# A change to a kernel

A Trainium2 kernel in raw Bass. Each change is traced through the code before it is run; then its result is given, and at the end why.

## The inputs

From the reference program:

~~~python
kernel_name = 'mk_sandwich_d1_jaxref_r8_130b8c'
~~~

The reference program's inputs, by name, type and shape:

~~~text
L0_attn_x: float32 [16, 512, 128]
L0_attn_Wq: float32 [128, 128]
L0_attn_bq: float32 [128]
L0_attn_Wk: float32 [128, 128]
L0_attn_bk: float32 [128]
L0_attn_Wv: float32 [128, 128]
L0_attn_bv: float32 [128]
L0_attn_Wp: float32 [128, 128]
L0_attn_bp: float32 [128]
L0_ffn_gate_w: float32 [128, 16]
L0_ffn_gate_b: float32 [16]
L0_ffn_w1: float32 [16, 128, 176]
L0_ffn_b1: float32 [16, 176]
L0_ffn_w3: float32 [16, 128, 176]
L0_ffn_b3: float32 [16, 176]
L0_ffn_w2: float32 [16, 176, 128]
L0_ffn_b2: float32 [16, 128]
L0_ffn_sw1: float32 [128, 352]
L0_ffn_sb1: float32 [352]
L0_ffn_sw3: float32 [128, 352]
L0_ffn_sb3: float32 [352]
L0_ffn_sw2: float32 [352, 128]
L0_ffn_sb2: float32 [128]
~~~

## The kernel

This version passes the check below. Parts that the changes do not touch are left out, as marked.

~~~python
from contextlib import ExitStack
import numpy as np
import concourse.bass as bass
from concourse import mybir
F32 = mybir.dt.float32
BF16 = mybir.dt.bfloat16
U32 = mybir.dt.uint32
I32 = mybir.dt.int32
ALU = mybir.AluOpType
ACT = mybir.ActivationFunctionType
AX = mybir.AxisListType
P = 128
NT = 4
NH, HS = 16, 8
HG = 4
NG = NH // HG
NPART = 3
ROWS = NPART * NPART * HS
SROWS = ROWS + NPART
TOPK = 2
ROW = P + 5
EVEN = 112
CAP = 72 * P
BG = 4
ROUND = 4
NEG = -1e30
EPS = 1e-5
FILL = 12
FIRST_FILL = 12
TAIL_FILL = 40
def free_ap(ap, dims, offset=0):
    return bass.AP(ap.tensor, ap.offset + offset, [list(ap.ap[0])] + [list(d) for d in dims])
class Steps:
    def __init__(self, sem, per):
        self.sem, self.per, self.k, self.base = sem, per, 0, 0
    def round(self, n):
        self.base, self.k = n * self.per, 0
    def did(self, instruction):
        self.k += 1
        instruction.then_inc(self.sem, 1)
    def value(self):
        return self.base + self.k
    def closed(self):
        assert self.k == self.per, (self.k, self.per)
def wait(eng, sem, value):
    if isinstance(value, int) and value <= 0:
        return
    eng.wait_ge(sem, value)
# ... lines 49 to 53 left out
FOLDED = 3 * NPART
LN_STEPS = 2 * NT
C_STEPS = LN_STEPS
Z_STEPS = LN_STEPS
ORDER = (
# ... lines 59 to 68 left out
START = (
# ... lines 70 to 75 left out
DRAIN = (
# ... lines 77 to 80 left out
OFFSET = dict(stats=4, rstd=4, normal=4, X=3, Q=3, cos=3, sin=3, R=3, T=3, second=3, third=3, V=1, p=1, M=1, N=1, O=1, s=0, v=0,
              mask=0, heads=0, Y=-1, W=-1, zstats=-1, zrstd=-1, Z=-1, residual=-1, rstats=-1, rrstd=-1, rnormal=-1,
              rX=-1, rL=-1, choose=-1, rexp=-1, chosen=-1, K=-2, place=-2, U=-2, G=-2, H=-2, D=-2, d=-2, fill=-1)
FIRST, LAST = -1, 0
GROUPED = ("s", "v", "mask", "heads")
WIDE_STEPS = ("V", "X", "Q", "Y", "W", "T", "p", "rX", "rL", "U")
MISC_STEPS = ("heads", "M", "K")
SCORE_STEPS = dict(s=1, D=1)
class Step:
    def __init__(self, what, offset, group, n):
        self.what, self.offset, self.group, self.n = what, offset, group, n
def schedule(text):
    steps = []
    for word in text.split():
        name, _, moved = word.partition("@")
        what = name.rstrip("0123456789.")
        at = [int(d) for d in name[len(what):].split(".") if d]
        group = at.pop(0) if what in GROUPED else 0
        steps.append(Step(what, int(moved) if moved else OFFSET[what], group, at[0] if at else 0))
    return steps
class Ring:
    def __init__(self, B, uses, buffers):
        self.users, self.at, self.buffers = [], {}, buffers
        for i in range(FIRST, B + LAST + 1):
            for step in steps_at(i, B):
                for part in range(uses(step)):
                    if 0 <= i + step.offset < B:
                        self.at[self.key(i + step.offset, step, part)] = len(self.users)
                        self.users.append((step, i + step.offset, part))
    def key(self, b, step, part):
        return b, step.what, step.group, step.n, part
    def buffer(self, b, step, part=0):
        return self.at[self.key(b, step, part)] % self.buffers
    def before(self, b, step, part=0):
        n = self.at[self.key(b, step, part)] - self.buffers
        return self.users[n] if n >= 0 else None
FRONT, STEPS, REST = schedule(START), schedule(ORDER), schedule(DRAIN)
CLOSING = schedule(ORDER.replace(" d1@-1 ", " ").replace(" d2@-1 ", " ").replace(" Z@0 ", " ").replace(" residual@0 ", " d1@-1 ")
                   .replace(" H1@-1 ", " d2@-1 "))
def steps_at(i, B):
    return FRONT if i < 0 else STEPS if i < B - 1 else CLOSING if i < B else REST
GATE = next(s for s in STEPS if s.what == "rL")
UPS = sorted((s for s in STEPS if s.what == "U"), key=lambda s: s.n)
def program(nc, x, Wq, bq, Wk, bk, Wv, bv, Wp, bp, gate_w, gate_b, w1, b1, w3, b3, w2, b2,
            sw1, sb1, sw3, sb3, sw2, sb2, cos, sin, out):
    B, T, C = x.shape
    E, _, INTER = w1.shape
    HALF = INTER // 2
    CH = [(c, min(P, sw1.shape[1] - c)) for c in range(0, sw1.shape[1], P)]
    NCH = len(CH)
    TS = B * NT * TOPK
    NBLK = -(-(TS + E) // BG) * BG
    NK = NT * TOPK
    SPARE = NBLK - TS
    WIDE_RING = Ring(B, lambda step: int(step.what in WIDE_STEPS), 2)
    SCORE_RING = Ring(B, lambda step: SCORE_STEPS.get(step.what, 0), 2)
    MISC_RING = Ring(B, lambda step: int(step.what in MISC_STEPS), 1)
    assert T == NT * P and C == P and B % 2 == 0
    SCALE = 1.0 / float(np.sqrt(HS))
    ctx = ExitStack()
    with ctx:
        def sb(name, shape, dt=F32):
            return ctx.enter_context(nc.sbuf_tensor(name, shape, dt))
        def sem(name):
            return ctx.enter_context(nc.semaphore(name))
        x1 = nc.dram_tensor("x1_scratch", [B, P, NT * C], F32, kind="Internal").ap()
        shared_d = nc.dram_tensor("shared_scratch", [B, P, NT * C], F32, kind="Internal").ap()
        sorted_d = nc.dram_tensor("sorted_scratch", [E * CAP + SPARE * P, ROW], F32, kind="Internal").ap()
        token_d = nc.dram_tensor("token_scratch", [(TS + 2 * 2 * SPARE) * P, C], F32, kind="Internal").ap()
        parts_d = [nc.dram_tensor(f"parts_scratch{n}", [2, NPART, P, T], BF16, kind="Internal").ap() for n in range(2)]
        wide = [ctx.enter_context(nc.psum_tensor(f"wide{n}", [P, 2, 512], F32)) for n in range(2)]
        score = [ctx.enter_context(nc.psum_tensor(f"score{n}", [P, 512], F32)) for n in range(2)]
        heads_ps = ctx.enter_context(nc.psum_tensor("heads_ps", [P, 512], F32))
        misc = ctx.enter_context(nc.psum_tensor("misc", [P, 512], F32))
        def view(tensor, dtype, dims, offset=0):
            flat = tensor[:].rearrange("p " + " ".join("abcd"[:len(tensor.shape) - 1]) + " -> p ("
                                       + " ".join("abcd"[:len(tensor.shape) - 1]) + ")") if len(tensor.shape) > 2 else tensor[:]
            if flat.dtype != dtype:
                flat = flat.bitcast(dtype)
            steps = [int(np.prod(dims[n + 1:])) for n in range(len(dims))]
            return free_ap(flat, [[a, b] for a, b in zip(steps, dims)], offset)
# ... lines 162 to 198 left out
        VEXT = NT * NH * 32
# ... lines 200 to 270 left out
        N_SHUFFLE = 2 * NPART * 16
        N_W = 10 * 16
# ... lines 273 to 276 left out
        def iterations(eng, body):
            for i in range(FIRST, B + LAST + 1):
                body(i)
        def exists(i, offset):
            return 0 <= i + offset < B
# ... lines 282 to 295 left out
        def score_free(eng, b, step, part=0):
            last = SCORE_RING.before(b, step, part)
            if last is None:
                return
            user, c, _ = last
            if user.what == "s":
                eng.wait_ge(exp_done, (c * NG + user.group) * P2_N + user.n + 1)
            else:
                eng.wait_ge(s_out_ready, c + 1)
        def misc_free(eng, b, step):
            last = MISC_RING.before(b, step)
            if last is None:
                return
            user, c, _ = last
            if user.what == "heads":
                eng.wait_ge(y_ready, c * NG + user.group + 1)
            elif user.what == "M":
                eng.wait_ge(m_ready[user.n], c + 1)
            else:
                eng.wait_ge(k_masked, c + 1)
        def gated_by_dve(b, n):
            return b * NCH + n >= (B - 1) * NCH - 2
        def apart(eng):
            eng.sem_inc(waits_passed, 1)
        def through(b, e, unit):
            return (unit // 2) * (b - e) + unit
        def until(b, e, unit):
            return (unit // 2) * (b - e)
# ... lines 324 to 340 left out
        before = sb("before", [P, P], BF16)
# ... lines 342 to 351 left out
        topi = sb("topi", [P, NT, 8], U32)
        chosen = [sb(f"chosen{n}", [P, NK + 1, E], BF16) for n in range(2)]
        zr = [sb(f"zr{n}", [P, NT, ROW]) for n in range(2)]
        hT = sb("hT", [P, T])
        place_e = sb("place_e", [P, NK, E])
        place_f = sb("place_f", [P, NK])
        places = [sb(f"places{n}", [P, NK], U32) for n in range(2)]
        n_f = sb("n_f", [E, 1])
        n_i = sb("n_i", [E, 1], I32)
# ... lines 361 to 371 left out
        s_h = [sb(f"s_h{n}", [P, T]) for n in range(2)]
        s_th = [sb(f"s_th{n}", [P, T]) for n in range(2)]
        s_g = [sb(f"s_g{n}", [P, T]) for n in range(2)]
        s_out = sb("s_out", [P, NT, P])
        z_all = view(qk4, F32, [B, NT, P], NH * T)
        x1_all = view(values, F32, [B, NT, P])
        e_x = [view(qk4, F32, [BG, ROW], E * 2 * INTER + n * BG * ROW) for n in range(ROUND)]
        e_y = [view(spread, F32, [BG, P], n * BG * P) for n in range(ROUND)]
        e_k = [sb(f"e_k{n}", [P, BG]) for n in range(ROUND)]
        e_w = [sb(f"e_w{n}", [P, BG]) for n in range(ROUND)]
        e_id = [sb(f"e_id{n}", [P, BG], U32) for n in range(ROUND)]
        e_xT = [view(xnT[1], F32, [P], n * P) for n in range(2)]
        e_th = [view(s_th[n], F32, [INTER]) for n in range(2)]
        e_s = [view(s_h[n], F32, [INTER]) for n in range(2)]
        e_a = [view(s_th[n], F32, [INTER], INTER) for n in range(2)]
        e_aT = [sb(f"e_aT{n}", [3 * P // 4, 2, P]) for n in range(2)]
        NY, LAG, NC = 4, 3, 3
        c_y = [view(front, F32, [NT, TOPK, P], n * NT * TOPK * P) for n in range(NY)]
        c_rstd = [sb(f"c_rstd{n}", [P, NT]) for n in range(NC)]
        c_nmr = [sb(f"c_nmr{n}", [P, NT]) for n in range(NC)]
        c_vareps = [sb(f"c_vareps{n}", [P, NT]) for n in range(NC)]
        c_mv = [sb(f"c_mv{n}", [P, NT, 2]) for n in range(NC)]
        f_rstd = sb("f_rstd", [P, NT])
        f_mv = sb("f_mv", [P, NT, 2])
        f_st = sb("f_st", [P, NT, 6])
        f_fw = sem("f_fw")
        sb13_halved = sem("sb13_halved")
        r_step = sem("r_step")
        r_vareps = sem("r_vareps")
        r_rstd = sem("r_rstd")
        r_normalised = sem("r_normalised")
        r_transposed = sem("r_transposed")
        r_xT_ready = sem("r_xT_ready")
        r_logits = sem("r_logits")
        r_biased = sem("r_biased")
        r_shifted = sem("r_shifted")
        r_exp = sem("r_exp")
        g_step = sem("g_step")
        r_chosen = sem("r_chosen")
        p_step = sem("p_step")
        p_total = sem("p_total")
        p_blocks = sem("p_blocks")
        p_ends = sem("p_ends")
        places_ready = sem("places_ready")
        k_ranked = sem("k_ranked")
        k_masked = sem("k_masked")
        k_step = sem("k_step")
        row_ready = sem("row_ready")
        row_numbered = sem("row_numbered")
        spare_filled = sem("spare_filled")
        carry_cleared = sem("carry_cleared")
        region_ready = sem("region_ready")
        tails_out = sem("tails_out")
        p_past = sem("p_past")
        p_experts = sem("p_experts")
        ones_filled = sem("ones_filled")
        rows_cleared = sem("rows_cleared")
        p_done = sem("p_done")
        w13_in = sem("w13_in")
        w13_first_in = sem("w13_first_in")
        w13_centred = sem("w13_centred")
        ones_set = sem("ones_set")
        w2_in = sem("w2_in")
        s_gate_up = sem("s_gate_up")
        s_gate_biased = sem("s_gate_biased")
        s_out_ready = sem("s_out_ready")
        s_stored = sem("s_stored")
        z_in = sem("z_in")
        e_step = sem("e_step")
        e_matched = sem("e_matched")
        weights_ready = sem("weights_ready")
        ids_ready = sem("ids_ready")
        d_out = [sem("d_out_even"), sem("d_out_odd")]
        s_up = sem("s_up")
        s_tanh = sem("s_tanh")
        s_up_biased = sem("s_up_biased")
        s_silu = sem("s_silu")
        s_gated = sem("s_gated")
        s_down = sem("s_down")
        e_in = [sem(f"e_in{n}") for n in range(ROUND)]
        e_transposed = sem("e_transposed")
        e_xT_ready = sem("e_xT_ready")
        e_up = sem("e_up")
        e_tanh = sem("e_tanh")
        e_silu = sem("e_silu")
        e_gated = sem("e_gated")
        e_across = sem("e_across")
        e_aT_ready = sem("e_aT_ready")
        e_down = sem("e_down")
        e_ready = sem("e_ready")
        e_stored = [sem(f"e_stored{n}") for n in range(ROUND)]
        x1_in = sem("x1_in")
        c_in = [sem(f"c_in{n}") for n in range(NY)]
        c_step = sem("c_step")
        c_summed = sem("c_summed")
        c_varied = sem("c_varied")
        c_rooted = sem("c_rooted")
        c_shift = sem("c_shift")
        c_normal = sem("c_normal")
        c_ready = sem("c_ready")
        c_stored = sem("c_stored")
        N_FW = 16 * (7 + 2 * NCH)
        N_IDENT = 10
        GROUPS = NBLK // BG
        ROUNDS = GROUPS // ROUND
        assert GROUPS % ROUND == 0 and B == 2 * (ROUNDS - 1) and (E + 1) * CAP < 1 << 24 and B * T <= CAP - P
        token_v = token_d[0:TS * P, :].rearrange("(b p t k) c -> b p (t k c)", b=B, t=NT, p=P)
        def c_sum(b):
            return wide[b % 4 // 2][:, b % 2, :].rearrange("p (t c) -> p t c", t=NT)
        def both(eng, sems, rounds, unit):
            for s in sems:
                eng.wait_ge(s, rounds // 2 * unit)
        def rounds(eng, body):
            for r in range(ROUNDS):
                for j in range(ROUND):
                    body(r, j, r == ROUNDS - 1 and j == ROUND - 1)
        @block.sync
        def _(sp):
            sp.dma_start(xt[:], x_v[0]).then_inc(x_in, 16)
            for w, s in ((wqkv[:, 0:P], Wq), (wqkv[:, P:2 * P], Wk), (wqkv[:, 2 * P:], Wv), (wp[:], Wp)):
                sp.dma_start(w, s).then_inc(weights_in, 16)
            for n, v in enumerate((bq, bk)):
                sp.dma_start(bqkv_bc[:, n * P:(n + 1) * P], row(v).to_broadcast([P, P])).then_inc(weights_in, 16)
# ... lines 495 to 509 left out
            def maxima_in(b, e, half):
                sp.wait_ge(m_ready[half], b + 1)
                for r in range(NPART):
                    sp.dma_start(q4[e][ROWS + r:ROWS + r + 1, half * NH // 2:(half + 1) * NH // 2, :],
                                 mparts[half][:, r, :]).then_inc(m_in[half], 16)
# ... lines 515 to 594 left out
            sp.wait_ge(p_done, 4)
            both(sp, d_out, B, 16 * NK)
            sp.wait_ge(spare_filled, 16)
            sp.wait_ge(tails_out, 16 * E)
            sp.wait_ge(p2_scores, B * P2_N * NG)
            def block_in(r, j):
                if r >= 1:
                    sp.wait_ge(e_ready, BG * (ROUND * (r - 1) + j + 1))
                    apart(sp)
                    sp.wait_ge(weights_ready, ROUND * (r - 1) + j + 1)
                    apart(sp)
                g = ROUND * r + j
                _, rows = nc.values_load_multi_w_load_instructions(
                    blk_row[0:1, g * BG:(g + 1) * BG], engines=(mybir.EngineType.SP,), min_val=0,
                    max_val=E * CAP + (SPARE - 1) * P, skip_runtime_bounds_check_because="counts bound them where they are made")
                for k, at in enumerate(rows):
                    sp.dma_start(e_x[j][:, k, :], sorted_d[bass.ds(at, P), :]).then_inc(e_in[j], 16)
# ... lines 612 to 628 left out
            def tokens_in(b):
                if b >= NY:
                    sp.wait_ge(c_summed, b - NY + 1)
                sp.dma_start(c_y[b % NY].rearrange("p t k c -> p (t k c)"), token_v[b]).then_inc(c_in[b % NY], 16)
            for b in range(NY):
                tokens_in(b)
            def tokens_out(b):
                sp.wait_ge(c_ready, b + 1)
                sp.dma_start(out_v[b], z_all[:, b, :, :]).then_inc(c_stored, 16)
# ... lines 638 to 647 left out
        def _(pool):
# ... lines 649 to 673 left out
            def inverse_deviation(out_, var, added, before, done, sums=vareps):
                apart(pool)
                nc.gpsimd.tensor_scalar(sums[:, 0:out_.shape[1]], var, EPS, None, ALU.add).then_inc(added, 1)
                pool.wait_ge(added, before + 1)
                nc.gpsimd.tensor_tensor(out_, sums[:, 0:out_.shape[1]], mhalf[:, 0:out_.shape[1]],
                                        ALU.pow).then_inc(done, 1)
            def normalised(src, mv_, rstd_, dst, centred, done, b):
                nc.gpsimd.tensor_tensor(dst, src[:], free_ap(mv_[:, 0, :], [[2, NT], [0, P]]), ALU.subtract).then_inc(centred, 1)
                pool.wait_ge(centred, b + 1)
                nc.gpsimd.tensor_tensor(dst, dst, free_ap(rstd_[:], [[1, NT], [0, P]]), ALU.mult).then_inc(done, 1)
            def body(i):
                for step in steps_at(i, B):
# ... lines 686 to 702 left out
                    elif step.what == "rnormal":
                        e = b % 2
                        wait(pool, d_out[e], until(b, e, 16 * NK))
                        apart(pool)
                        nc.gpsimd.iota(zr[e][:, :, P + 1:P + 2].rearrange("p t c -> p (t c)"), pattern=[[TOPK, NT]],
# ... lines 708 to 713 left out
                    elif step.what == "H":
                        f = (b * NCH + n) % 2
                        m = CH[n][1]
                        pool.wait_ge(s_silu, b * NCH + n + 1)
                        pool.wait_ge(s_gate_biased, b * NCH + n + 1)
                        if n == 0:
                            wait(pool, s_down, b)
                        nc.gpsimd.tensor_tensor(s_aT[n][0:m], s_h[f][0:m], s_g[f][0:m], ALU.mult).then_inc(s_gated, 1)
                    elif step.what == "d":
                        e = b % 2
                        if n == 0:
                            if b == 0:
                                pool.wait_ge(ones_set, 2)
                            pool.wait_ge(places_ready, b + 1)
                            pool.wait_ge(row_ready, b + 1)
                            pool.wait_ge(row_numbered, b + 1)
                            pool.wait_ge(r_normalised, b + 1)
                        apart(pool)
                        nc.gpsimd.indirect_dma_start(
                            out=sorted_d[:, :], out_offset=bass.IndirectOffsetOnAxis(ap=places[e][:, n:n + 1], axis=0),
                            in_=zr[e][:, n // TOPK, :], in_offset=None).then_inc(d_out[e], 16)
                    elif step.what == "rrstd":
                        pool.wait_ge(r_step, (b + 1) * LN_STEPS)
                        inverse_deviation(f_rstd[:], f_mv[:].rearrange("p t s -> p (t s)")[:, 1:2 * NT:2], r_vareps, b, r_rstd,
                                          vareps3)
                    elif step.what == "mask":
                        pool.wait_ge(exp_done, b * P2_N * NG + P2_N * step.group + (4, 8, 10, 11)[n])
                        apart(pool)
                        nc.gpsimd.affine_select(
                            out=prob[n][:, :, 0:P], in_=prob[n][:, :, 0:P], compare_op=ALU.is_ge, fill=0.0,
                            base=0, pattern=[[0, HG], [1, P]], channel_multiplier=-1).then_inc(masked, 1)
                    elif step.what == "sin":
                        if n == 0:
                            if b == 0:
                                pool.wait_ge(weights_in, N_W)
                            pool.wait_ge(qk_biased, b + 1)
                            wait(pool, rotated, 2 * b)
                        nc.gpsimd.tensor_tensor(
                            free_ap(rb[:, n, :], [[HS, 2 * NH], [2, HS // 2], [1, 2]]),
                            free_ap(qk[:, n, :], [[HS, 2 * NH], [2, HS // 2], [-1, 2]], 1),
                            free_ap(sin_sb[:, n, :], [[0, 2 * NH], [2, HS // 2], [1, 2]]),
                            ALU.mult).then_inc(rope_sin, 1)
                    elif step.what == "R":
                        pool.wait_ge(rope_cos, b + 1)
                        pool.wait_ge(rope_sin, NT * (b + 1))
                        wait(pool, qk_transposed, b)
                        heads_first = [[P, NT], [HS, NH], [1, HS]]
                        for half in range(2):
                            nc.gpsimd.tensor_tensor(free_ap(rot[:, half * NT // 2, 0, :], [[P, NT], [1, NH], [NH, HS]]),
                                                    free_ap(ra[:, half * NT // 2, :], heads_first),
                                                    free_ap(rb[:, half * NT // 2, :], heads_first), ALU.add).then_inc(rotated, 1)
                    elif step.what == "residual" and b < B - 1:
                        pool.wait_ge(z_ready, b + 1)
                        pool.wait_ge(xr_in, 16 * (b + 1))
                        nc.gpsimd.tensor_tensor(z[:], z[:], xr[:], ALU.add).then_inc(x1_ready, 1)
                    elif step.what == "third":
                        pool.wait_ge(part2_ready, b + 1)
                        nc.gpsimd.tensor_tensor(parts[:, n, 2, :], rest[:, n, :], parts[:, n, 1, :],
                                                ALU.subtract).then_inc(part3_ready, 1)
            pool.wait_ge(ident_ready, N_IDENT)
            iterations(pool, body)
            pool.wait_ge(p_done, 4)
            def home(r, j, last):
                g = ROUND * r + j
                pool.wait_ge(ids_ready, g + 1)
                for k in range(BG):
                    pool.wait_ge(e_ready, g * BG + k + 1)
                    apart(pool)
                    nc.gpsimd.indirect_dma_start(
                        out=token_d[:, :], out_offset=bass.IndirectOffsetOnAxis(ap=e_id[j][:, k:k + 1], axis=0),
                        in_=e_y[j][:, k, :], in_offset=None).then_inc(e_stored[j], 16)
            rounds(pool, home)
            def root(b):
                pool.wait_ge(c_varied, b + 1)
                if b >= NC:
                    pool.wait_ge(c_normal, NT * (b - NC + 1))
                nc.gpsimd.tensor_tensor(c_rstd[b % NC][:], c_vareps[b % NC][:], mhalf[:], ALU.pow).then_inc(c_rooted, 1)
            def finish(b):
                pool.wait_ge(c_normal, NT * (b + 1))
                nc.gpsimd.tensor_tensor(z_all[:, b, :, :], z_all[:, b, :, :], x1_all[:, b, :, :], ALU.add).then_inc(c_ready, 1)
            pool.wait_ge(x1_in, 16 * B)
            for b in range(B):
                root(b)
                if b >= 2:
                    finish(b - 2)
            finish(B - 2)
            finish(B - 1)
        @block.scalar
        def _(act):
            act.wait_ge(ident_ready, N_IDENT)
            for n in range(2):
                act.dma_start(k4[n][ROWS:SROWS, :, :], free_ap(onesb[0:NPART, :], [[0, NH * NT], [1, P]])).then_inc(rows_filled, 16)
            def body(i):
                for step in steps_at(i, B):
                    if not exists(i, step.offset):
                        continue
                    b, g, n = i + step.offset, step.group, step.n
                    e = b % 2
                    if step.what in WIDE_STEPS:
                        unit = wide[WIDE_RING.buffer(b, step)]
                    if step.what == "s":
                        kb, hs_ = P2_UNITS[n]
                        u = g * P2_N + n
                        N = T - kb * P
                        act.wait_ge(p2_scores, b * P2_N * NG + u + 1)
                        wait(act, pv_done, (b * NG + g - 1) * NT + kb + 1)
                        nc.scalar.activation(free_ap(prob[kb][:, hs_[0], :], [[1, N * len(hs_)]]),
                                             score[SCORE_RING.buffer(b, step)][:, 0:N * len(hs_)],
                                             ACT.Exp, scale=SCALE).then_inc(exp_done, 1)
                    elif step.what == "v" and n == NT - 1:
                        act.wait_ge(pv_done, (b * NG + g + 1) * NT)
                        wait(act, heads_transposed, b * NG + g)
                        nc.scalar.activation(oT[:], heads_ps[:], ACT.Copy).then_inc(heads_copied, 1)
                    elif step.what == "M":
                        act.wait_ge(max_transposed[n], b + 1)
                        wait(act, m_in[n], 16 * NPART * b)
                        nc.scalar.activation(mparts[n][:, 0, :], misc[0:NH // 2 * NT, 0:P], ACT.Copy, scale=-1.0).then_inc(m_first[n], 1)
                    elif step.what == "N":
                        act.wait_ge(m_rest[n], b + 1)
                        nc.scalar.activation(mparts[n][:, 1, :], misc[0:NH // 2 * NT, P:2 * P], ACT.Copy).then_inc(m_second[n], 1)
                    elif step.what == "Y":
                        act.wait_ge(y_transposed, b + 1)
                        wait(act, projected, b)
# ... lines 837 to 889 left out
            def x_back(n, k):
                act.wait_ge(e_transposed, n + 1)
                if not (isinstance(n, int) and n < 2):
                    act.wait_ge(e_up, n - 1)
                nc.scalar.activation(e_xT[k % 2][:], (heads_ps, misc)[k % 2][:, 0:P], ACT.Copy).then_inc(e_xT_ready, 1)
            def a_back(n, k):
                act.wait_ge(e_across, n + 1)
                if not (isinstance(n, int) and n < 2):
                    act.wait_ge(e_down, n - 1)
                nc.scalar.activation(e_aT[k % 2][0:HALF, :, :], score[k % 2][0:HALF, 0:2 * P].rearrange("p (a b) -> p a b", a=2),
                                     ACT.Copy).then_inc(e_aT_ready, 1)
            def experts(r, j, last):
                for k in range(BG):
                    n = (ROUND * r + j) * BG + k
                    if not (last and k == BG - 1):
                        x_back(n + 1, k + 1)
                    act.wait_ge(e_up, n + 1)
                    if not (isinstance(n, int) and n < 2):
                        act.wait_ge(e_silu, n - 1)
                    nc.scalar.activation(e_th[k % 2][:], wide[k % 2][:, 0, 0:INTER], ACT.Tanh, scale=0.5).then_inc(e_tanh, 1)
                    if n >= 2:
                        a_back(n - 2, k)
# ... lines 912 to 921 left out
        def _(dve):
            nc.vector.memset(chosen[0][:, NK, :], 0.0).then_inc(carry_cleared, 1)
            for n in range(2):
                nc.vector.memset(zr[n][:, :, P:P + 1], 1.0).then_inc(ones_set, 1)
# ... lines 926 to 938 left out
            def normalised_heads(i, g):
                dve.wait_ge(heads_transposed, i * NG + g + 1)
                hv = misc[:].rearrange("p (t h d) -> p t h d", t=NT, h=HG)
                if g == 0:
                    wait(dve, y_transposed, i)
                nc.vector.reciprocal(rinv[:].rearrange("p t (h o) -> p t h o", o=1), hv[:, :, :, HS:HS + 1]).then_inc(rinv_ready, 1)
                dve.wait_ge(rinv_ready, i * NG + g + 1)
                nc.vector.tensor_tensor(free_ap(y[:, 0, :], [[P, NT], [HS, HG], [1, HS]], g * HG * HS),
                                        hv[:, :, :, 0:HS],
                                        free_ap(rinv[:, 0, :], [[HG, NT], [1, HG], [0, HS]]),
                                        ALU.mult).then_inc(y_ready, 1)
            def statistics(steps, src, st_, mv_):
                for t in range(NT):
                    steps.did(nc.vector.bn_stats(st_[:, t, :], src[:, t, :]))
                dve.wait_ge(steps.sem, steps.value())
                apart(dve)
                for t in range(NT):
                    steps.did(nc.vector.bn_aggr(mv_[:, t, :], st_[:, t, :]))
            rs = Steps(r_step, LN_STEPS)
            gs = Steps(g_step, 5 + 2 * NT)
            def link(ins):
                gs.did(ins)
                dve.wait_ge(g_step, gs.value())
            def over_tiles(ap, step, inner):
                return free_ap(ap, [[step, NT]] + inner)
            def shifted_logits(b, unit):
                dve.wait_ge(r_logits, b + 1)
                gs.round(b)
                nc.vector.tensor_tensor(lg[:], unit[:, 0, 0:NT * E].rearrange("p (t e) -> p t e", t=NT),
                                             over_tiles(gb_bc[:], 0, [[1, E]]), ALU.add).then_inc(r_biased, 1)
                dve.wait_ge(r_biased, b + 1)
                link(nc.vector.tensor_reduce(lmax[:], lg[:], axis=AX.X, op=ALU.max))
                nc.vector.tensor_tensor(lg[:], lg[:], over_tiles(lmax[:], 1, [[0, E]]), ALU.subtract).then_inc(r_shifted, 1)
            def choose(b):
# ... lines 973 to 986 left out
                link(nc.vector.tensor_tensor(
                    chosen[e][:, 0:NK, :].rearrange("p (t k) e -> p t k e", k=TOPK),
                    free_ap(iota_e[:], [[0, NT], [0, TOPK], [1, E]]),
                    free_ap(topi[:, 0, :], [[8, NT], [1, TOPK], [0, E]]), ALU.is_equal))
                wait(dve, d_out[e], until(b, e, 16 * NK))
                nc.vector.tensor_copy(zr[e][:, :, P + 2:P + 3], topi[:, :, 0:1])
                nc.vector.tensor_copy(zr[e][:, :, P + 3:P + 4], top[:, :, 0:1])
                nc.vector.tensor_tensor(zr[e][:, :, P + 4:P + 5], top[:, :, 1:2], top[:, :, 0:1], ALU.subtract).then_inc(row_ready, 1)
                wait(dve, k_ranked, b)
                with nc.allow_low_precision("whole numbers up to 128"):
                    nc.vector.tensor_reduce(chosen[1 - e][:, NK, :], chosen[e][:].rearrange("p c e -> p e c"), axis=AX.X,
                                            op=ALU.add).then_inc(r_chosen, 1)
                gs.closed()
            def splits():
                dve.wait_ge(ident_ready, N_IDENT)
                nc.vector.tensor_scalar(regionb[:], region[:], 1.0 / P, None, ALU.mult).then_inc(region_ready, 1)
            ps = Steps(p_step, 5)
            def pstep(ins):
                ps.did(ins)
                dve.wait_ge(p_step, ps.value())
            def normalised_tiles(dst, mv_, rstd_, done):
                for t in range(NT):
                    last = nc.vector.tensor_scalar(dst[:, t, 0:P], z[:, t, :], mv_[:, t, 0:1], rstd_[:, t:t + 1],
                                                   ALU.subtract, ALU.mult)
                last.then_inc(done, 1)
# ... lines 1012 to 1024 left out
            def rows_and_experts():
                dve.wait_ge(p_experts, 1)
                nc.vector.scalar_tensor_tensor(out=blk_row[:], in0=score[1][:, 0:NBLK], scalar=float(P), in1=iota_row[:],
                                               op0=ALU.mult, op1=ALU.add).then_inc(p_done, 1)
                nc.vector.tensor_scalar(blk_f[:], score[0][:, 0:NBLK], float(E - 1), None, ALU.min).then_inc(p_done, 1)
                dve.wait_ge(p_done, 3)
                nc.vector.tensor_copy(blk_expert[:], blk_f[:]).then_inc(p_done, 1)
            def body(i):
                for step in steps_at(i, B):
# ... lines 1034 to 1055 left out
                    elif step.what == "place":
                        dve.wait_ge(k_ranked, b + 1)
                        nc.vector.tensor_tensor(place_e[:], misc[:, 0:NK * E].rearrange("p (c e) -> p c e", e=E),
                                                chosen[e][:, 0:NK, :], ALU.mult).then_inc(k_masked, 1)
                        dve.wait_ge(k_masked, b + 1)
                        nc.vector.tensor_reduce(place_f[:], place_e[:], axis=AX.X, op=ALU.add).then_inc(k_step, 1)
                        wait(dve, d_out[e], until(b, e, 16 * NK))
                        dve.wait_ge(k_step, b + 1)
                        nc.vector.tensor_copy(places[e][:], place_f[:]).then_inc(places_ready, 1)
# ... lines 1065 to 1102 left out
                        ln1.closed()
                    elif step.what == "Q":
                        dve.wait_ge(qk_made, b + 1)
                        if b == 0:
                            dve.wait_ge(weights_in, N_W)
                        wait(dve, rope_sin, NT * b)
                        nc.vector.tensor_tensor(qk[:], unit[:].rearrange("p a (t c) -> p (a t) c", c=2 * P),
                                                free_ap(bqkv_bc[:], [[0, NT], [1, 2 * P]]), ALU.add).then_inc(qk_biased, 1)
                    elif step.what == "cos":
                        dve.wait_ge(qk_biased, b + 1)
                        if b == 0:
                            dve.wait_ge(weights_in, N_W)
                        wait(dve, rotated, 2 * b)
                        nc.vector.tensor_tensor(free_ap(ra[:, 0, :], [[2 * P, NT], [HS, 2 * NH], [1, HS]]),
                                                free_ap(qk[:, 0, :], [[2 * P, NT], [HS, 2 * NH], [1, HS]]),
                                                free_ap(cos_sb[:, 0, :], [[HS, NT], [0, 2 * NH], [1, HS]]),
                                                ALU.mult).then_inc(rope_cos, 1)
                    elif step.what == "T":
                        dve.wait_ge(part1_ready, b + 1)
                        wait(dve, part3_ready, 2 * b)
                        nc.vector.tensor_tensor(rest[:], unit[:], parts[:, :, 0, :], ALU.subtract).then_inc(rest_ready, 1)
                    elif step.what == "p":
                        j, hs_ = P1_UNITS[n % len(P1_UNITS)]
                        dve.wait_ge(p1_scores, b * P1_N + n + 1)
                        if n % (P1_N // 2) == 0:
                            wait(dve, max_transposed[n // (P1_N // 2)], b)
                        L = (j + 1) * P
                        src = unit[:, :, 0:L] if j >= 2 else free_ap(unit[:, 0, :], [[L, HG], [1, L]])
                        h0 = n // len(P1_UNITS) * HG + hs_[0]
                        nc.vector.tensor_reduce(mx[:, h0:h0 + len(hs_), j:j + 1], src, axis=AX.X,
                                                op=ALU.max).then_inc(p1_max, 1)
                    elif step.what == "N":
                        dve.wait_ge(m_first[n], b + 1)
                        nc.vector.scalar_tensor_tensor(out=misc[0:NH // 2 * NT, P:2 * P], in0=misc[0:NH // 2 * NT, 0:P], scalar=-1.0,
                                                       in1=mparts[n][:, 0, :], op0=ALU.mult, op1=ALU.subtract).then_inc(m_rest[n], 1)
                    elif step.what == "O":
                        dve.wait_ge(m_second[n], b + 1)
                        nc.vector.tensor_tensor(mparts[n][:, 2, :], misc[0:NH // 2 * NT, P:2 * P], mparts[n][:, 1, :],
                                                ALU.subtract).then_inc(m_ready[n], 1)
                    elif step.what == "heads":
                        normalised_heads(b, g)
                    elif step.what == "Z" and b == B - 1:
                        dve.wait_ge(z_rstd, b + 1)
                        normalised_tiles(z, mv2, rstd2, z_ready)
                    elif step.what == "residual" and b == B - 1:
                        dve.wait_ge(z_ready, b + 1)
                        dve.wait_ge(xr_in, 16 * (b + 1))
                        nc.vector.tensor_tensor(z[:], z[:], xr[:], ALU.add).then_inc(x1_ready, 1)
                    elif step.what == "rnormal" and b == B - 1:
                        wait(dve, d_out[e], until(b, e, 16 * NK))
                        dve.wait_ge(r_rstd, b + 1)
                        normalised_tiles(zr[e], f_mv, f_rstd, r_normalised)
                    elif step.what == "zstats":
                        zs.round(b)
                        dve.wait_ge(z_biased, b + 1)
                        statistics(zs, z, st2, mv2)
                        zs.closed()
            iterations(dve, body)
            dve.wait_ge(p_done, 4)
            dve.wait_ge(w13_in, 96)
            dve.wait_ge(w13_first_in, 32)
            nc.vector.tensor_tensor(w13_sb[0:P - 1, :, :], w13_sb[0:P - 1, :, :], w13_first[0:P - 1, :, :],
                                    ALU.subtract).then_inc(w13_centred, 1)
            def expert_out(n, k, r, j):
                dve.wait_ge(e_down, n + 1)
                if k == 0:
                    dve.wait_ge(weights_ready, ROUND * r + j + 1)
                nc.vector.tensor_scalar(e_y[j][:, k, :], wide[n % 2][:, 1, 0:P], e_w[j][:, k:k + 1], None,
                                        ALU.mult).then_inc(e_ready, 1)
            def named(r, j, k):
                g = ROUND * r + j
                column = lambda c: e_x[j][:, :, P + 1 + c:P + 2 + c].rearrange("p k c -> p (k c)")
                if k == 0:
                    dve.wait_ge(e_in[j], 16 * BG * (r + 1))
                    nc.vector.tensor_tensor(e_k[j][:], column(1), blk_f[:, g * BG:(g + 1) * BG], ALU.not_equal).then_inc(e_matched, 1)
                elif k == 1:
                    if r >= 1:
                        dve.wait_ge(e_stored[j], 16 * BG * r)
                    dve.wait_ge(e_matched, g + 1)
                    nc.vector.tensor_tensor(e_w[j][:], column(3), e_k[j][:], ALU.mult).then_inc(e_step, 1)
                    nc.vector.tensor_tensor(e_id[j][:], column(0), e_k[j][:], ALU.add).then_inc(ids_ready, 1)
                elif k == 2:
                    dve.wait_ge(e_step, g + 1)
                    nc.vector.tensor_tensor(e_w[j][:], e_w[j][:], column(2), ALU.add).then_inc(weights_ready, 1)
            def experts(r, j, last):
                for k in range(BG):
                    n = (ROUND * r + j) * BG + k
                    named(r, j, k)
                    dve.wait_ge(e_tanh, n + 1)
                    nc.vector.scalar_tensor_tensor(out=e_s[k % 2][:], in0=e_th[k % 2][:], scalar=1.0, in1=wide[k % 2][:, 0, 0:INTER],
                                                   op0=ALU.add, op1=ALU.mult).then_inc(e_silu, 1)
                    dve.wait_ge(e_silu, n + 1)
                    if not (isinstance(n, int) and n < 2):
                        dve.wait_ge(e_across, n - 1)
                    nc.vector.scalar_tensor_tensor(out=e_a[k % 2][:], in0=e_s[k % 2][:], scalar=0.5,
                                                   in1=wide[k % 2][:, 0, INTER:2 * INTER],
                                                   op0=ALU.mult, op1=ALU.mult).then_inc(e_gated, 1)
                    if k >= 3:
                        expert_out(n - 3, k - 3, r, j)
                    elif j >= 1:
                        expert_out(n - 3, k + BG - 3, r, j - 1)
                    elif r >= 1:
                        expert_out(n - 3, k + BG - 3, r - 1, ROUND - 1)
            rounds(dve, experts)
            expert_out(NBLK - 3, BG - 3, ROUNDS - 1, ROUND - 1)
            expert_out(NBLK - 2, BG - 2, ROUNDS - 1, ROUND - 1)
            expert_out(NBLK - 1, BG - 1, ROUNDS - 1, ROUND - 1)
            cs = Steps(c_step, C_STEPS)
            def measured(b):
                cs.round(b)
                dve.wait_ge(c_summed, b + 1)
                statistics(cs, c_sum(b), f_st, c_mv[b % NC])
                dve.wait_ge(c_step, cs.value())
                cs.closed()
                nc.vector.tensor_scalar(c_vareps[b % NC][:], c_mv[b % NC][:].rearrange("p t s -> p (t s)")[:, 1:2 * NT:2], EPS, None,
                                        ALU.add).then_inc(c_varied, 1)
            def shift(b):
                dve.wait_ge(c_rooted, b + 1)
                if b >= NC:
                    dve.wait_ge(c_normal, NT * (b - NC + 1))
                nc.vector.scalar_tensor_tensor(out=c_nmr[b % NC][:], in0=c_mv[b % NC][:].rearrange("p t s -> p (t s)")[:, 0:2 * NT:2],
                                               scalar=-1.0, in1=c_rstd[b % NC][:], op0=ALU.mult, op1=ALU.mult).then_inc(c_shift, 1)
            for b in range(B):
# ... lines 1226 to 1230 left out
        def _(pe):
            pe.wait_ge(ident_ready, N_IDENT)
            pe.wait_ge(filled, 4)
            def kept_busy(count):
                for _ in range(count):
                    nc.tensor.matmul(heads_ps[:], onesb[:], free_ap(onesb[:], [[0, NT], [1, P]]), start=True, stop=True)
            kept_busy(FIRST_FILL)
            def body(i):
                for step in steps_at(i, B):
# ... lines 1240 to 1249 left out
                    elif step.what == "K":
# ... lines 1251 to 1254 left out
                        misc_free(pe, b, step)
                        o = misc[:, 0:NK * E]
                        every = lambda ap, count: free_ap(ap, [[0, count], [1, E]])
                        nc.tensor.matmul(o, onesb[:], every(regionb[:], NK), start=True, stop=False)
                        nc.tensor.matmul(o, before[:], chosen[e][:, 0:NK, :].rearrange("p c e -> p (c e)"), start=False, stop=False)
                        for c in range(NK - 1):
                            nc.tensor.matmul(o[:, (c + 1) * E:], onesb[:], every(chosen[e][:, c, :], NK - 1 - c), start=False, stop=False)
                        nc.tensor.matmul(o, onesb[:], every(chosen[e][:, NK, :], NK), start=False, stop=True).then_inc(k_ranked, 1)
                    elif step.what == "fill":
                        pe.wait_ge(heads_copied, B * NG)
                        kept_busy(n)
                    elif step.what == "counts":
                        pe.wait_ge(heads_copied, B * NG)
                        counts = chosen[B % 2][:, NK, :]
                        nc.tensor.matmul(heads_ps[0:E, 0:1], counts, onesb[:, 0:1], start=True, stop=True)
                        nc.tensor.matmul(heads_ps[:, P:P + E], onesb[:], counts, start=True, stop=True).then_inc(p_total, 1)
# ... lines 1271 to 1303 left out
                    elif step.what == "s":
                        kb, hs_ = P2_UNITS[n]
                        u = g * P2_N + n
                        N = T - kb * P
# ... lines 1308 to 1340 left out
                    elif step.what == "p":
# ... lines 1342 to 1344 left out
                        L = (j + 1) * P
# ... lines 1346 to 1412 left out
            def experts_of(g, groups_=1):
                _, values = nc.values_load_multi_w_load_instructions(
                    blk_expert[0:1, bass.ds(g * BG, groups_ * BG)], engines=(mybir.EngineType.PE,), min_val=0, max_val=E - 1,
                    skip_runtime_bounds_check_because="a minimum bounds them where they are made")
                return list(values)
            def x_across(n, k, r, j):
                if k == 0:
                    pe.wait_ge(e_in[j], 16 * BG * (r + 1))
                if not (isinstance(n, int) and n < 2):
                    pe.wait_ge(e_xT_ready, n - 1)
                nc.tensor.transpose((heads_ps, misc)[k % 2][:, 0:P], e_x[j][:, k, 1:P + 1], ident[:]).then_inc(e_transposed, 1)
            def a_across(n, k):
                pe.wait_ge(e_gated, n + 1)
                if not (isinstance(n, int) and n < 2):
                    pe.wait_ge(e_aT_ready, n - 1)
                for half in range(2):
                    last = nc.tensor.transpose(score[k % 2][0:HALF, half * P:(half + 1) * P],
                                               e_a[k % 2][:, half * HALF:(half + 1) * HALF], ident[:])
                last.then_inc(e_across, 1)
            def down(n, k, expert):
                pe.wait_ge(e_aT_ready, n + 1)
                if not (isinstance(n, int) and n < 2):
                    pe.wait_ge(e_ready, n - 1)
                o = wide[k % 2][:, 1, 0:P]
                nc.tensor.matmul(o, e_aT[k % 2][0:HALF, 0, :], w2_sb[0:HALF, expert, 0, :], start=True, stop=False)
                nc.tensor.matmul(o, e_aT[k % 2][0:HALF + 1, 1, :], w2_sb[:, expert, 1, :], start=False, stop=True).then_inc(e_down, 1)
# ... lines 1439 to 1459 left out
            def round_of_groups(r, last):
                of = [None] * BG + experts_of(0) if isinstance(r, int) and r == 0 else experts_of(r * ROUND - 1, 2)
                for j in range(ROUND):
                    of = experts(r, j, last and j == ROUND - 1, of, j < ROUND - 1)
                return of
# ... lines 1465 to 1475 left out
            def tokens_summed(b):
                if b >= 4:
                    pe.wait_ge(c_normal, NT * (b - 3))
                pe.wait_ge(c_in[b % NY], 16 * (b // NY + 1))
                if b == 0:
                    pe.wait_ge(z_in, 16 * B)
                nc.tensor.matmul(c_sum(b), ident[:], z_all[:, b, :, :], start=True, stop=False)
                nc.tensor.matmul(c_sum(b), ident[:], c_y[b % NY][:, :, 0, :], start=False, stop=False)
                nc.tensor.matmul(c_sum(b), ident[:], c_y[b % NY][:, :, 1, :], start=False, stop=True).then_inc(c_summed, 1)
# ... lines 1485 to 1488 left out
NAMES = ["attn_x", "attn_Wq", "attn_bq", "attn_Wk", "attn_bk", "attn_Wv", "attn_bv", "attn_Wp", "attn_bp",
         "ffn_gate_w", "ffn_gate_b", "ffn_w1", "ffn_b1", "ffn_w3", "ffn_b3", "ffn_w2", "ffn_b2",
         "ffn_sw1", "ffn_sb1", "ffn_sw3", "ffn_sb3", "ffn_sw2", "ffn_sb2"]
def rope_tables(length, dim):
    inv = (np.float32(1.0) / np.float32(10000.0) ** (np.arange(dim // 2, dtype=np.float32) * np.float32(2.0) / np.float32(dim))).astype(np.float32)
    ang = np.arange(length, dtype=np.float32)[:, None] * inv[None, :]
    c = np.repeat(np.cos(ang), 2, axis=1)
    s = np.repeat(np.sin(ang), 2, axis=1) * np.tile(np.array([-1.0, 1.0], np.float32), dim // 2)
    lay = lambda a: np.ascontiguousarray(a.astype(np.float32).reshape(length // P, P, dim).transpose(1, 0, 2))
    return lay(c), lay(s)
def kernel(**inputs):
# ... lines 1500 to 1506 left out
    for name, a in arrays.items():
        args.append(nc.dram_tensor(name, a.shape, mybir.dt.from_np(a.dtype), kind="ExternalInput").ap())
    out = nc.dram_tensor("out", arrays["attn_x"].shape, F32, kind="ExternalOutput").ap()
# ... lines 1510 to 1513 left out
~~~

## The check

Each version is built for the chip and then run in the instruction-level simulator with its race detector on. The run must end, and the outputs must be finite and agree with the reference within bounds. A version can fail by a data race, a semaphore race, a deadlock, NaN or inf, wrong values, a read of memory that it has not written, or a refusal by the build. The simulator fills memory that was never written with NaN and refuses most reads of bytes that still belong to an earlier tile.

## Change 1, to the kernel above

~~~diff
--- before.py
+++ after.py
@@ -1161,6 +1161,7 @@
             dve.wait_ge(p_done, 4)
             dve.wait_ge(w13_in, 96)
             dve.wait_ge(w13_first_in, 32)
+            dve.wait_ge(d_out[(B - 1) % 2], 16 * (B // 2 * NK - 1))
             nc.vector.tensor_tensor(w13_sb[0:P - 1, :, :], w13_sb[0:P - 1, :, :], w13_first[0:P - 1, :, :],
                                     ALU.subtract).then_inc(w13_centred, 1)
             def expert_out(n, k, r, j):
~~~

### Trace

1. The diff has one hunk. In the vector queue, after `iterations(dve, body)` and three existing waits, it adds `dve.wait_ge(d_out[(B - 1) % 2], 16 * (B // 2 * NK - 1))`. The line reads semaphore `d_out[1]`, because B is even by the assert. It touches no buffer, bank or shape, and it has no increment. The next instruction is the subtraction that centres `w13_sb`.

2. The names are checked first. `d_out = [sem("d_out_even"), sem("d_out_odd")]` exists before the blocks. `NK = NT * TOPK` is 8 and B is an int, so the value is a plain integer. A wait on a DMA semaphore is legal on the vector queue, and `choose` already contains `wait(dve, d_out[e], ...)`. No operand rule is broken.

3. The writers of `d_out[1]` are the Pool steps `d`: `nc.gpsimd.indirect_dma_start(... in_=zr[e][:, n // TOPK, :] ...).then_inc(d_out[e], 16)`, with `e = b % 2` and n running from 0 to 7. Each odd b therefore adds 8 × 16 = 128.
   With B = 8 as a worked value, b = 1 brings the count to 128, b = 3 to 256, b = 5 to 384 and b = 7 to 512. The added wait asks for 16 × (4 × 8 − 1) = 496. In general it asks for the full total less 16, which falls inside the last batch.

4. Can the wait hang? The total of 16 × B/2 × NK exceeds the value by 16. SP already needs that total in `both(sp, d_out, B, 16 * NK)`. The last scatters need `places_ready`, `row_ready`, `row_numbered` and `r_normalised` at B. The DVE increments among these come from steps inside `iterations(dve, body)`, which precede the wait on the same queue. Pool does not need `w13_centred` in its printed scatter code, and the increments arrive from DMA. No cycle appears, so deadlock is set aside.

5. Which increments meet the value? For the odd batches before the last, `until(b, e, 16 * NK)` is (16·8 // 2) × (b − e). For b = 3 that is 64 × 2 = 128, and for b = 7 it is 64 × 6 = 384, the closed total of the earlier batches. Pool waits for it at `rnormal` and DVE waits for it before rewriting `zr[e]` and `places[e]`. When the last batch starts, 384 is complete and only its own eight DMAs remain.

6. Are those eight ordered among themselves? Between two `d` steps the printed code has only `apart(pool)`, which is `eng.sem_inc(waits_passed, 1)`. That is an increment and not a wait on the previous DMA. The waits under `if n == 0:` occur once. All eight scatters of b = B − 1 may thus be in flight together on one semaphore.
   The Trainium skill's DMA page says that engines finish independently, that nothing orders DMAs across the 16 engines, and that with DMAs in flight sharing a semaphore a later one's early completions can fill the count. An intermediate value does not say which bytes landed. Pool's issue order therefore does not settle it.

7. So 496 above 384 is 112 out of 128. It can be met by scatters 0 to 6 complete, or by any other seven, or by parts of all eight. Different sets of increments satisfy the same wait, and the remaining increments are not ordered with it.
   The existing printed waits on this semaphore, `until(...)` and `both(...)`, all sit on batch totals, where every increment issued so far is required. The added value is the one that is not on such a boundary.

8. Could an earlier wait on DVE already have the last batch finished, making the wait trivially met? The lines just before it are `p_done` at 4, `w13_in` at 96 and `w13_first_in` at 32. `p_done` is incremented by DVE itself in the printed lines. It counts block tables, which come from `p_experts`, and carries nothing from the scatters.
   The loads behind `w13_in` and `w13_first_in` are in lines left out, so whether their issuer had first waited for `d_out` cannot be shown. The full wait by SP that is printed stands later, before `block_in`, and DVE first sees its effect through `e_in` in `named`, after the added line. No printed line closes the question.

9. Data after the wait is considered briefly. The centring reads `w13_sb` and `w13_first`, covered by their own waits. It does not read `sorted_d` or `zr`. SP still waits for the full `d_out` before reading `sorted_d`, so an early release of DVE changes no value and opens no data race.

10. Weighing: values, operands and progress hold, and the extra wait protects nothing that is read next. The one fault is the semaphore itself, a threshold 16 short of the total over eight unordered DMAs, which different increments can meet. The forecast is a semaphore race reported at the added wait. The remaining doubt is an unseen order through the `w13_in` loads.

Verdict before the run: it fails with a semaphore race (chance of passing: 10 in 100).

### Result

The version failed with a semaphore race.

~~~text
SemaphoreRace: DVE (I-12547) waits for semaphore $217 d_out_odd >= 1008, which can be met by Pool (I-4420) (incremented it to 912), Pool (I-4424) (incremented it to 928), Pool (I-4428) (incremented it to 944), Pool (I-4432) (incremented it to 960), Pool (I-4436) (incremented it to 976), Pool (I-4440) (incremented it to 992), Pool (I-4444) (incremented it to 1008) and also by Pool (I-4424) (incremented it to 928), Pool (I-4428) (incremented it to 944), Pool (I-4432) (incremented it to 960), Pool (I-4436) (incremented it to 976), Pool (I-4440) (incremented it to 992), Pool (I-4444) (incremented it to 1008), Pool (I-4448) (incremented it to 1024): on hardware the wait may pass after either.
~~~

## Trying a fix

Steps 6 and 7 found this fault. B is 16, so the total on `d_out_odd` is 1024 and the added wait asks for 1008: increments I-4420 to I-4444 meet it, and so do I-4424 to I-4448. The repair tried here requires all 64 scatters.

~~~diff
--- before.py
+++ after.py
@@ -1162,5 +1162,5 @@
             dve.wait_ge(w13_in, 96)
             dve.wait_ge(w13_first_in, 32)
-            dve.wait_ge(d_out[(B - 1) % 2], 16 * (B // 2 * NK - 1))
+            dve.wait_ge(d_out[(B - 1) % 2], 16 * (B // 2 * NK))
             nc.vector.tensor_tensor(w13_sb[0:P - 1, :, :], w13_sb[0:P - 1, :, :], w13_first[0:P - 1, :, :],
                                     ALU.subtract).then_inc(w13_centred, 1)
~~~

At 1024 every increment of `d_out_odd` is needed, so no other set can meet the wait; SP already waits for this total through `both`. The vector queue still waits for the odd scatters before it centres `w13_sb`. The new risk is a cycle, if the last scatter needed later vector work, but its printed waits depend only on DVE steps inside `iterations`. Left-out lines leave a small doubt. Chance of passing: 95 in 100.

The patched version passed the check.

The run confirms that 1024 removes the race and that the longer wait brings no deadlock; the patched version was not run on a chip. The patch cures the fault and keeps the change's wait. It gives up centring `w13_sb` while the last increments of the odd scatters are outstanding. The forecast's "its printed waits depend only on DVE steps" is too wide: no printed DVE step increments `row_numbered`. No other printed `d_out` wait has the slip.

## Why change 1 failed

The Trainium skill's DMA page decides the case: an intermediate value of a semaphore shared by DMAs in flight does not tell which bytes landed. Among DMAs in flight on one semaphore, and unless earlier waits already show it met, a value that leaves an increment out is safe only if that increment is ordered after the wait or after the increments that the wait counted; among the eight scatters of the last batch neither holds.

Before the change, the printed waits on `d_out` stood on batch totals. The centring had its own waits on `w13_in` and `w13_first_in`, and SP took the full total before reading `sorted_d`.

By the code, an early pass on a chip would do no harm, since the passing kernel has no such wait there; not run.

The trace in hindsight. The forecast was right, and for the right cause; steps 6 and 7 decided it, and they hold. The worked B = 8 gave 496 above 384; the real B is 16, with 1008 above 896, the same 112 of 128.

Step 8 rested partly on left-out lines: that `p_done` "carries nothing from the scatters" was not shown, since only three of its four increments are printed and what leads to `p_experts` is hidden. The result settles that doubt and the one over the `w13_in` loads: no earlier wait orders the last batch before the added line.

Step 4's finding of no cycle is borne out by the patched version, which waits for the full total at the same place and ends. Step 9's finding of no data race agrees with the message, which names only the semaphore.

To carry over. When a wait is added on a semaphore that several DMAs in flight increment, check that every increment it does not count is ordered after the wait or after the increments it counts. Where the DMAs are not ordered, a value one DMA short can be met by different sets, and the check refuses it even if nothing read afterwards depends on it.
